# A change to a kernel

A Trainium2 kernel in Tile for eight cores. Each change is traced through the code before it is run; then its result is given, and at the end why.

## The inputs

From the reference program:

~~~python
kernel_name = 'mk_prb_d2_jaxref_r8_1b3f9f'
~~~

The reference program's inputs, by name, type and shape, before any split over the cores:

~~~text
L0_attn_seq: bfloat16 [4, 256, 256]
L0_attn_w_norm: bfloat16 [256]
L0_attn_w_qkv: bfloat16 [256, 6144]
L0_attn_w_out: bfloat16 [2048, 256]
L0_attn_pm: bfloat16 [2, 32, 16, 64]
L0_ffn_weight: bfloat16 [256, 256]
L0_ffn_bias: bfloat16 [256]
L0_ffn_ln_gamma: bfloat16 [256]
L0_ffn_ln_beta: bfloat16 [256]
L1_attn_w_qkv: bfloat16 [2560, 256]
L1_attn_w_o: bfloat16 [256, 2048]
L1_ffn_w_fc: bfloat16 [1024, 256]
L1_ffn_w_proj: bfloat16 [256, 1024]
~~~

## The kernel

This version passes the check below.

~~~python
import contextlib
import numpy as np
import ml_dtypes
from concourse import mybir
import concourse.bass as bass
from concourse.libnrt import PhysicalAddress, get_dma_mask_from_physical, logical_to_physical_core_id
AF = mybir.ActivationFunctionType
ALU = mybir.AluOpType
AX = mybir.AxisListType
BF = mybir.dt.bfloat16
F32 = mybir.dt.float32
EPS32 = float(np.finfo(np.float32).eps)
def input_shard_spec():
    return {
        "L0_attn_seq": (("core_a", "core_b"), None, None),
        "L0_attn_w_out": (("core_a", "core_b", "hbm"), None),
        "L0_attn_pm": (None, ("core_a", "core_b", "hbm"), None, None),
        "L1_attn_w_o": (None, "hbm"),
        "L1_ffn_w_fc": (("core_a", "core_b", "hbm"), None),
        "L1_ffn_w_proj": (None, ("core_a", "core_b", "hbm")),
    }
def _tables():
    i = np.arange(32, dtype=np.float64)
    inv = 1.0 / 10000.0 ** (2.0 * i / 64.0)
    ang = inv[:, None] * np.arange(256, dtype=np.float64)[None, :]
    c, s = np.cos(ang), np.sin(ang)
    J = np.zeros((128, 128))
    for m in range(128):
        J[m + 32 if m % 64 < 32 else m - 32, m] = 1.0 if m % 64 < 32 else -1.0
    t = np.concatenate([np.concatenate([c] * 4, 0), np.concatenate([-s, s, -s, s], 0), np.concatenate([s] * 4, 0), J], 1)
    return np.ascontiguousarray(t.astype(np.float32).astype(ml_dtypes.bfloat16))
def kernel(tc, ins, outs):
    nc = tc.nc
    with (
        tc.sbuf_pool(name="sb", bufs=1) as P,
        tc.sbuf_pool(name="wk", bufs=3) as W,
        tc.psum_pool(name="pbig", bufs=5) as PB,
        tc.psum_pool(name="pmm", bufs=3) as PM,
    ):
        with tc.manual_schedule():
            _body(tc, nc, ins, outs[0], P, W, PB, PM)
def _body(tc, nc, ins, out, P, W, PB, PM):
    V, S, G, T = nc.vector, nc.scalar, nc.gpsimd, nc.tensor
    def bcast(ap, n):
        return ap.unsqueeze(2).to_broadcast([ap.shape[0], ap.shape[1], n])
    def fl(ap):
        n = len(ap.shape)
        return ap.rearrange("p a b -> p (a b)") if n == 3 else ap.rearrange("p a b c -> p (a b c)")
    def mm():
        return PM.tile([128, 512], F32, name="mmps", tag="mmps")
    def mmb():
        return PM.tile([128, 1024], BF, name="mmps", tag="mmps")
    def big():
        return PB.tile([128, 512], F32, name="big", tag="big")
    def bigb():
        return PB.tile([128, 1024], BF, name="big", tag="big")
    def fill(n, cols=512):
        t = big()
        for _ in range(n):
            T.matmul(t[:, 0:cols], lhsT=ones[:, 0:128], rhs=ones[:, 0:cols], start=True, stop=True)
    ones = P.tile([128, 512], BF, name="ones")
    V.memset(ones[:, 0:128], 1.0)
    V.memset(ones[:, 128:512], 1.0)
    ident = P.tile([128, 128], BF, name="ident")
    G.affine_select(out=ident[:], in_=ones[:, 0:128], pattern=[[-1, 128]], compare_op=ALU.is_equal,
                    fill=0.0, base=0, channel_multiplier=1)
    nident = P.tile([128, 128], BF, name="nident")
    V.tensor_scalar(out=nident[:], in0=ident[:], scalar1=-1.0, scalar2=None, op0=ALU.mult)
    sme = P.tile([128, 8, 11], F32, name="sme")
    sm = P.tile([128, 11], F32, name="sm")
    smeb, smb = sme[:].bitcast(BF), sm[:].bitcast(BF)
    pieces = [(0, 0, 256), (1, 0, 256)]
    every = [P.tile([128, 8, n], BF, name=f"every{i}") for i, (_, _, n) in enumerate(pieces)]
    xs = P.tile([128, 2, 2, 256], BF, name="xs")
    tl = P.tile([128, 2, 256], BF, name="tl")
    tqT = P.tile([128, 2, 256], BF, name="tqT")
    vcol = P.tile([128, 6], F32, name="vcol")
    x = P.tile([128, 2, 256], BF, name="x")
    nc.scalar.dma_start(out=x[:], in_=ins["L0_attn_seq"][0].rearrange("(n p) d -> p n d", p=128))
    pid = nc.sync.partition_id()
    ph = pid % 2
    wqs = P.tile([128, 2, 256], BF, name="wqs")
    nc.sync.dma_start(out=wqs[:], in_=ins["L0_attn_w_qkv"][:, bass.ds(pid * 256, 256)].rearrange("(n p) o -> p n o", p=128))
    pm = P.tile([4, 2, 128], BF, name="pm")
    nc.scalar.dma_start(out=pm[:], in_=ins["L0_attn_pm"].rearrange("k (c r) j e -> (k c) r (j e)", r=2)[:, :, 0:128])
    fcs = P.tile([128, 2, 256], BF, name="fcs")
    nc.scalar.dma_start(out=fcs[:, 0, :], in_=ins["L1_ffn_w_fc"][:, :])
    wos = P.tile([128, 2, 256], BF, name="wos")
    nc.scalar.dma_start(out=wos[:], in_=ins["L0_attn_w_out"].rearrange("(n p) d -> p n d", p=128))
    nc.sync.dma_start(out=fcs[:, 1, :].rearrange("p (n c) -> p n c", n=2), in_=ins["L1_ffn_w_proj"].rearrange("(n p) c -> p n c", p=128))
    l0w = P.tile([128, 2, 256], BF, name="l0w")
    nc.sync.dma_start(out=l0w[:], in_=ins["L0_ffn_weight"].rearrange("(n p) d -> p n d", p=128))
    nc.scalar.preload_act_table_set("gelu_and_others")
    wqkv = ins["L1_attn_w_qkv"]
    wn = P.tile([128, 10, 256], BF, name="wn")
    nc.sync.dma_start(out=wn[:, 8:10, :], in_=wqkv[2048:2560, :].rearrange("(b h p) d -> h p b d", b=2, h=2)[bass.ds(ph, 1)].rearrange("h p b d -> (h p) b d"))
    nc.sync.dma_start(out=wn[:, 0:8, :], in_=wqkv[bass.ds(ph * 1024, 1024), :].rearrange("(n p) d -> p n d", p=128))
    vec = P.tile([6, 128], BF, name="vec")
    hm = P.tile([128, 4], F32, name="hm")
    V.memset(hm[:], -0.5)
    DK = P.tile([128, 2, 4], BF, name="DK")
    V.memset(DK[:], 0.0)
    DV = P.tile([128, 2, 5], BF, name="DV")
    V.memset(DV[:], 0.0)
    onesf = P.tile([128, 128], F32, name="onesf")
    V.memset(onesf[:], 1.0)
    PT = P.tile([41, 256], BF, name="PT")
    V.memset(PT[:], -1.0)
    V.memset(PT[32:41, :], 1.0)
    VA = P.tile([128, 2, 2, 65], BF, name="VA")
    V.memset(VA[:, :, :, 64:65], 1.0)
    hv = nc.vector.partition_id() % 2
    fill(6)
    wtg = P.tile([128, 2, 8, 256], BF, name="wtg")
    stack = contextlib.ExitStack()
    cc = stack.enter_context(tc.collective(replica_groups=[list(range(8))], shared_outs=[sme[:], wtg[:]], sems=3))
    recv = cc.sems
    Bm = P.tile([41, 256], BF, name="Bm")
    vecs = ["L0_attn_w_norm", "L0_ffn_ln_gamma", "L0_ffn_ln_beta"]
    def vload(j):
        G.dma_start(out=vec[2 * j:2 * j + 2, :], in_=ins[vecs[j]].rearrange("(n p) -> n p", p=128))
    for j in range(3):
        vload(j)
    G.dma_start(out=Bm[40:41, :], in_=ins["L0_ffn_bias"].rearrange("(o d) -> o d", o=1))
    st = P.tile([128, 2, 6], F32, name="st")
    mv = P.tile([128, 2, 2], F32, name="mv")
    for n in range(2):
        V.bn_stats(out=st[:, n, :], in_=x[:, n, :])
    dkv = P.tile([4, 2, 2, 64], BF, name="dkv")
    V.tensor_tensor(out=dkv[:, 0], in0=pm[:, :, 64:128], in1=pm[:, :, 0:64], op=ALU.subtract)
    V.tensor_tensor(out=dkv[:, 1], in0=pm[:, :, 64:128], in1=pm[:, :, 0:64], op=ALU.add)
    for n in range(2):
        V.bn_aggr(out=mv[:, n, :], in_=st[:, n, :])
    rr = P.tile([128, 2, 2], F32, name="rr")
    rw = P.tile([128, 2, 2], F32, name="rw")
    V.tensor_scalar(out=rw[:, 0, :], in0=mv[:, :, 1], scalar1=1.0 + EPS32, scalar2=EPS32 * 1e-5, op0=ALU.mult, op1=ALU.add)
    V.tensor_scalar(out=rw[:, 1, :], in0=mv[:, :, 1], scalar1=1.0 + 1e-5, scalar2=1e-10, op0=ALU.mult, op1=ALU.add)
    for i in range(2):
        G.tensor_tensor(out=rr[:, i, :], in0=rw[:, i, :], in1=hm[:, 0:2], op=ALU.pow)
    dps = bigb()
    for j in range(2):
        T.transpose(dps[:, j * 4:j * 4 + 4], dkv[:, j].rearrange("p a b -> p (a b)"), ident[0:4, 0:4])
    wqp = bigb()
    for c in range(2):
        for n in range(2):
            T.transpose(wqp[:, c * 256 + n * 128:c * 256 + n * 128 + 128], wqs[:, n, c * 128:(c + 1) * 128], ident[:])
    DKf, DVf = fl(DK[:]), fl(DV[:])
    V.tensor_copy(out=DKf[0:64, 0:8:6], in_=dps[0:64, 0:2])
    V.tensor_copy(out=DKf[64:128, 1:8:6], in_=dps[64:128, 0:2])
    V.tensor_copy(out=DVf[0:64, 0:10:7], in_=dps[0:64, 2:4])
    V.tensor_copy(out=DVf[64:128, 1:10:7], in_=dps[64:128, 2:4])
    V.tensor_copy(out=DVf[:, 4:10:5], in_=dps[:, 6:8])
    wqT = P.tile([128, 2, 256], BF, name="wqT")
    junk = P.tile([128, 512], BF, name="junk")
    lacc = P.tile([128, 1], F32, name="lacc")
    S.activation(out=junk[:, 0:256], in_=fcs[:, 0, :], func=AF.Abs, accum_out=sm[:, 9:10])
    V.tensor_copy(out=fl(wqT[:]), in_=wqp[:, 0:512])
    S.activation(out=junk[:, 0:256], in_=fcs[:, 1, :], func=AF.Abs, accum_out=sm[:, 10:11])
    abp = big()
    fl2 = abp[:, 256:512]
    def fill2(n):
        for _ in range(n):
            T.matmul(fl2, lhsT=ones[:, 0:128], rhs=ones[:, 0:256], start=True, stop=True)
    fill2(1)
    for k in range(2):
        for c in range(2):
            T.matmul(abp[:, 8 + k * 5:13 + k * 5], lhsT=wos[:, c, k * 128:(k + 1) * 128], rhs=DV[:, c, :], start=(c == 0), stop=(c == 1))
    for k in range(2):
        for c in range(2):
            T.matmul(abp[:, k * 4:k * 4 + 4], lhsT=wqT[:, c, k * 128:(k + 1) * 128], rhs=DK[:, c, :], start=(c == 0), stop=(c == 1))
    def xsn(w, n):
        V.tensor_scalar(out=xs[:, w, n, :], in0=x[:, n, :], scalar1=mv[:, n, 0:1], scalar2=rr[:, w, n:n + 1], op0=ALU.subtract, op1=ALU.mult)
    xsn(0, 0)
    V.tensor_copy(out=smb[:, 0:18], in_=abp[:, 0:18])
    cc.remote_dma_broadcast_einops(sme[:], sm[:], remote_sem=recv[0], repeat="R p f -> S p R f")
    cc.wait_inc(recv[0], 16, acquire=[sme[:]])
    S.activation(out=junk[:], in_=fl(l0w[:]), func=AF.Abs, accum_out=lacc[:])
    l0T = bigb()
    for c in range(2):
        for n in range(2):
            T.transpose(l0T[:, c * 256 + n * 128:c * 256 + n * 128 + 128], l0w[:, n, c * 128:(c + 1) * 128], ident[:])
    vps = bigb()
    T.transpose(vps[:, 0:6], vec[:], ident[0:6, 0:6])
    lps = abp[:, 48:49]
    T.matmul(lps, lhsT=onesf[:], rhs=lacc[:], start=True, stop=True)
    nmr = P.tile([128, 1], F32, name="nmr")
    V.scalar_tensor_tensor(out=nmr[:], in0=mv[:, 0, 0:1], scalar=-1.0, in1=rr[:, 1, 0:1], op0=ALU.mult, op1=ALU.mult)
    xsn(0, 1)
    S.activation(out=xs[:, 1, 0, :], in_=x[:, 0, :], func=AF.Identity, scale=rr[:, 1, 0:1], bias=nmr[:])
    V.tensor_copy(out=vcol[:], in_=vps[:, 0:6])
    xsn(1, 1)
    tab = P.tile([128, 896], BF, name="tab")
    G.dma_start(out=tab[:], in_=nc.inline_tensor(_tables(), name="ropetab")[:])
    G.memset(every[0][:], 0.0)
    woT = P.tile([128, 8, 256], BF, name="woT")
    tp = bigb()
    for n in range(2):
        for c in range(2):
            T.transpose(tp[:, c * 256 + n * 128:c * 256 + n * 128 + 128], xs[:, 0, n, c * 128:(c + 1) * 128], ident[:])
    tp2 = bigb()
    for n in range(2):
        for c in range(2):
            T.transpose(tp2[:, c * 256 + n * 128:c * 256 + n * 128 + 128], xs[:, 1, n, c * 128:(c + 1) * 128], ident[:])
    xps = [mm(), mm()]
    for n in range(2):
        T.matmul(xps[n][:, 0:256], lhsT=ident[:], rhs=x[:, n, :], start=True, stop=False)
    xrT = P.tile([128, 2, 128], BF, name="xrT")
    xfT = P.tile([128, 2, 256], BF, name="xfT")
    for c in range(2):
        S.activation(out=xrT[:, c, :], in_=tp[:, c * 256:(c + 1) * 256].rearrange("p (t two) -> p t two", two=2)[:, :, 1], func=AF.Copy, scale=vcol[:, c:c + 1])
    lm = P.tile([128, 2], F32, name="lm")
    V.tensor_scalar(out=lm[:, 0:1], in0=lps, scalar1=0.5 / 65536.0, scalar2=0.5e-5, op0=ALU.mult, op1=ALU.add)
    V.tensor_scalar(out=lm[:, 1:2], in0=lps, scalar1=-0.5 / 65536.0, scalar2=-0.5e-5, op0=ALU.mult, op1=ALU.add)
    V.tensor_scalar(out=fl(tl[:]), in0=l0T[:, 0:512], scalar1=lm[:, 1:2], scalar2=None, op0=ALU.is_lt)
    AB = P.tile([128, 18, 8], BF, name="AB")
    ABr = AB[:].rearrange("p c r -> p r c")
    V.tensor_copy(out=ABr[:, :, 0:8], in_=smeb[:, :, 0:8])
    V.tensor_copy(out=ABr[:, :, 8:18], in_=smeb[:, :, 8:18])
    w2 = bigb()
    for k in range(2):
        for b in range(2):
            T.transpose(w2[:, k * 256 + b * 128:k * 256 + b * 128 + 128], wn[:, 8 + b, k * 128:(k + 1) * 128], ident[:])
    V.scalar_tensor_tensor(out=fl(tqT[:]), in0=l0T[:, 0:512], scalar=lm[:, 0:1], in1=fl(tl[:]), op0=ALU.is_gt, op1=ALU.subtract)
    ddp = big()
    dd = ddp[0:32, 0:128]
    for k in range(2):
        T.matmul(dd, lhsT=AB[:, k * 4:k * 4 + 4, :].rearrange("p c r -> p (c r)"), rhs=xrT[:, k, :], start=(k == 0), stop=(k == 1))
    btp = mmb()
    for k in range(2):
        T.transpose(btp[0:40, k * 128:(k + 1) * 128], AB[:, 8 + k * 5:13 + k * 5, :].rearrange("p c r -> p (c r)"), ident[:])
    for c in range(2):
        if c:
            S.activation(out=PT[0:32, 1:256:2], in_=dd, func=AF.Tanh, scale=0.0625)
        S.activation(out=xfT[:, c, :], in_=tp2[:, c * 256:(c + 1) * 256], func=AF.Identity, scale=vcol[:, 2 + c:3 + c], bias=vcol[:, 4 + c:5 + c])
    gps = abp[:, 32:48]
    T.matmul(gps.rearrange("p (r s) -> p r s", s=2), lhsT=onesf[:], rhs=sme[:, :, 9:11], start=True, stop=True)
    gs = P.tile([128, 2], F32, name="gs")
    gam = P.tile([128, 3, 2], F32, name="gam")
    TOT = 262144.0
    V.tensor_scalar(out=Bm[0:40, :], in0=btp[0:40, 0:256], scalar1=0.5, scalar2=None, op0=ALU.mult)
    V.tensor_reduce(out=gs[:], in_=gps.rearrange("p (r s) -> p s r", s=2), axis=AX.X, op=ALU.add)
    V.tensor_scalar(out=gam[:, 1, :], in0=gs[:], scalar1=0.5 / TOT, scalar2=0.5e-6, op0=ALU.mult, op1=ALU.add)
    V.tensor_scalar(out=gam[:, 2, :], in0=gs[:], scalar1=-0.5 / TOT, scalar2=-0.5e-6, op0=ALU.mult, op1=ALU.add)
    def xf(k, n):
        T.matmul(xps[n][:, 0:256], lhsT=xfT[:, k, n * 128:(n + 1) * 128], rhs=tqT[:, k, :], start=False, stop=(k == 1))
    for n in range(2):
        xf(0, n)
    for n in range(2):
        T.matmul(xps[n][:, 0:256], lhsT=PT[:, n * 128:(n + 1) * 128], rhs=Bm[:], start=False, stop=False)
    for n in range(2):
        xf(1, n)
    wT = P.tile([128, 2, 1280], BF, name="wT")
    def w0trans(k):
        tile = bigb()
        for b in range(8):
            T.transpose(tile[:, b * 128:(b + 1) * 128], wn[:, b, k * 128:(k + 1) * 128], ident[:])
        return tile
    S.copy(out=wT[:, :, 1024:1280], in_=w2[:, 0:512].rearrange("p (k c) -> p k c", k=2))
    sg = P.tile([128, 2, 2, 256], BF, name="sg")
    wts = P.tile([128, 2, 256], BF, name="wts")
    def tern(j, eng):
        for i in range(2):
            eng.tensor_scalar(out=sg[:, i, j, :], in0=fcs[:, j, :], scalar1=gam[:, 1 + i, j:j + 1], scalar2=None, op0=ALU.is_lt if i else ALU.is_gt)
    def tern_t(j):
        ps = big()
        for b in range(2):
            for i in range(2):
                T.matmul(ps[:, b * 128:b * 128 + 128], lhsT=sg[:, i, j, b * 128:(b + 1) * 128], rhs=(nident if i else ident)[:],
                         start=(i == 0), stop=(i == 1))
        S.copy(out=wts[:, j, :], in_=ps[:, 0:256])
    x1 = P.tile([128, 2, 256], F32, name="x1")
    wK = P.tile([128, 2, 2, 2, 128], BF, name="wK")
    def wk(k, copy):
        kw = wT[:, k, 1024:1152].rearrange("p (v e) -> p v e", v=2)
        copy(out=wK[:, k, :, 0, :].rearrange("p v (u e) -> p v u e", u=2),
                      in_=kw.unsqueeze(2).to_broadcast([128, 2, 2, 64]))
        for h in range(2):
            copy(out=wK[:, k, :, 1, :].rearrange("p v (u e) -> p v u e", u=2)[:, :, :, h * 32:h * 32 + 32],
                          in_=kw[:, :, 32 - h * 32:64 - h * 32].unsqueeze(2).to_broadcast([128, 2, 2, 32]))
    st1 = P.tile([128, 2, 6], F32, name="st1")
    mv1 = P.tile([128, 2, 2], F32, name="mv1")
    rv = P.tile([128, 2, 2], F32, name="rv")
    r = P.tile([128, 2, 2], F32, name="r")
    xn = P.tile([128, 2, 256], BF, name="xn")
    xnT = P.tile([128, 2, 256], BF, name="xnT")
    def stats(n):
        V.bn_stats(out=st1[:, n, :], in_=xps[n][:, 0:256])
    def aggr(n, mid=None):
        V.bn_aggr(out=mv1[:, n, :], in_=st1[:, n, :])
        if mid:
            mid()
        V.tensor_scalar(out=rv[:, 0, n:n + 1], in0=mv1[:, n, 1:2], scalar1=1e-5, scalar2=None, op0=ALU.add)
        G.tensor_tensor(out=r[:, 0, n:n + 1], in0=rv[:, 0, n:n + 1], in1=hm[:, 0:1], op=ALU.pow)
    def norm(n):
        V.tensor_scalar(out=xn[:, n, :], in0=xps[n][:, 0:256], scalar1=mv1[:, n, 0:1], scalar2=r[:, 0, n:n + 1],
                        op0=ALU.subtract, op1=ALU.mult)
    def normT(n):
        xnp = mmb()
        for c in range(2):
            T.transpose(xnp[:, c * 128:c * 128 + 128], xn[:, n, c * 128:(c + 1) * 128], ident[:])
        V.tensor_copy(out=xnT[:, :, n * 128:(n + 1) * 128], in_=xnp[:, 0:256].rearrange("p (c t) -> p c t", c=2))
    kp = P.tile([128, 2, 2, 256], BF, name="kp")
    qp = P.tile([128, 2, 8, 256], BF, name="qp")
    kabs = [P.tile([128, 2, 2, 128], BF, name=f"kab{t}") for t in range(2)]
    krs = [P.tile([128, 2, 2, 128], BF, name=f"kr{t}") for t in range(2)]
    qes = [P.tile([128, 8, 128], BF, name=f"qe{t}") for t in range(2)]
    def pe_k(t):
        tk = slice(t * 128, (t + 1) * 128)
        ps = mm() if t else big()
        for ab in range(2):
            for v in range(2):
                o = ps[:, ab * 256 + v * 128:ab * 256 + v * 128 + 128]
                for k in range(2):
                    T.matmul(o, lhsT=wK[:, k, v, ab, :], rhs=xnT[:, k, tk], start=(k == 0), stop=(k == 1))
        if t:
            return ps[:].rearrange("p (a v t) -> p a v t", a=2, v=2)
        S.copy(out=kabs[t][:].rearrange("p a b c -> p (a b c)"), in_=ps[:])
        return kabs[t][:]
    def dve_k(t, kab, mid=None):
        tk = slice(t * 128, (t + 1) * 128)
        tv = tab[:, 0:512].rearrange("p (a t) -> p a t", a=2)[:, :, tk]
        V.tensor_tensor(out=krs[t][:], in0=kab, in1=tv.unsqueeze(2).to_broadcast([128, 2, 2, 128]), op=ALU.mult)
        if mid:
            mid()
        V.tensor_tensor(out=kp[:, 0, :, tk], in0=krs[t][:, 0], in1=krs[t][:, 1], op=ALU.add)
    def pe_j(t, on_act=True):
        tk = slice(t * 128, (t + 1) * 128)
        ps = mm()
        T.matmul(ps[:, 0:256].rearrange("p (v t) -> p v t", v=2), lhsT=tab[:, 768:896], rhs=kp[:, 0, :, tk], start=True, stop=True)
        (S.copy if on_act else V.tensor_copy)(out=kp[:, 1, :, tk], in_=ps[:, 0:256].rearrange("p (v t) -> p v t", v=2))
    def pe_v():
        ps = mm()
        for t in range(2):
            for k in range(2):
                T.matmul(ps[:, t * 128:(t + 1) * 128], lhsT=xnT[:, k, t * 128:(t + 1) * 128], rhs=wT[:, k, 1152:1280], start=(k == 0), stop=(k == 1))
        return lambda: V.tensor_copy(out=VA[:, :, :, 0:64], in_=ps[:, 0:256].rearrange("p (t v e) -> p t v e", t=2, v=2))
    q1late = []
    def q1ev():
        q1late.pop()()
    def pe_q(t, h):
        tk = slice(t * 128, (t + 1) * 128)
        ps = mm() if t > h else big()
        for c in range(4 * h, 4 * h + 4):
            for k in range(2):
                T.matmul(ps[:, (c % 4) * 128:(c % 4) * 128 + 128], lhsT=wT[:, k, c * 128:(c + 1) * 128], rhs=xnT[:, k, tk],
                         start=(k == 0), stop=(k == 1))
        if (t, h) == (1, 0):
            return ps[:].rearrange("p (c t) -> p c t", c=4)
        def ev():
            S.copy(out=qes[t][:, 4 * h:4 * h + 4, :].rearrange("p a b -> p (a b)"), in_=ps[:])
        if t:
            q1late.append(ev)
        else:
            ev()
        return qes[t][:, 4 * h:4 * h + 4, :]
    def dve_q(t, h, q):
        tk = slice(t * 128, (t + 1) * 128)
        for j in range(2):
            tv = tab[:, j * 512 + t * 128:j * 512 + t * 128 + 128].unsqueeze(1).to_broadcast([128, 4, 128])
            (G if t and h else V).tensor_tensor(out=qp[:, j, 4 * h:4 * h + 4, tk], in0=q, in1=tv, op=ALU.mult)
    at = P.tile([128, 2, 16, 64], BF, name="at")
    atT = P.tile([128, 2, 8, 128], BF, name="atT")
    rcs = P.tile([128, 2, 16], F32, name="rcs")
    pk = {}
    def scores(kt, qt, kv):
        p = P.tile([128, 2, 4, 128], BF, name=f"pk{kt}{qt}{kv}")
        pk[kt, qt, kv] = p
        pss = [big(), big()]
        for j in range(2):
            for par in range(2):
                T.matmul(pss[par][:].rearrange("p (c q) -> p c q", c=4), lhsT=kp[64 * par:64 * par + 64, j, kv, kt * 128:kt * 128 + 128],
                         rhs=qp[64 * par:64 * par + 64, j, 4 * kv:4 * kv + 4, qt * 128:qt * 128 + 128],
                         start=(j == 0), stop=(j == 1))
        for par in range(2):
            S.activation(out=p[:, par].rearrange("p c q -> p (c q)"), in_=pss[par][:], func=AF.Exp, scale=0.125)
        if kt == qt:
            G.affine_select(out=p[:].rearrange("p a c q -> p (a c) q"), in_=p[:].rearrange("p a c q -> p (a c) q"),
                            pattern=[[0, 8], [1, 128]], compare_op=ALU.is_ge, fill=0.0, base=0, channel_multiplier=-1)
    QC = float((128.0 - 1e-6) / 128.0)
    def clipmax(i, name):
        g = P.tile([128, 3], F32, name=name)
        V.tensor_reduce(out=g[:, 0:1], in_=i, axis=AX.X, op=ALU.max, apply_absolute_value=True)
        return g
    def clip(o, i, g):
        V.tensor_scalar(out=g[:, 1:2], in0=g[:, 0:1], scalar1=QC, scalar2=None, op0=ALU.mult)
        V.tensor_scalar(out=g[:, 2:3], in0=g[:, 0:1], scalar1=-QC, scalar2=None, op0=ALU.mult)
        V.tensor_scalar(out=o, in0=i, scalar1=g[:, 1:2], scalar2=g[:, 2:3], op0=ALU.min, op1=ALU.max)
    xo = P.tile([128, 256], BF, name="xo")
    xc = P.tile([128, 256], BF, name="xc")
    fsc = P.tile([128, 1], F32, name="fsc")
    tern(0, V)
    tern_t(0)
    wk(0, G.tensor_copy)
    cc.remote_dma_broadcast_einops(wtg[:, 0], wts[:, 0], remote_sem=recv[1], repeat="R p f -> S p R f")
    wk(1, S.copy)
    stats(0)
    aggr(0)
    stats(1)
    aggr(1)
    tern(1, G)
    for n in range(2):
        S.copy(out=x1[:, n, :], in_=xps[n][:, 0:256])
    for k in range(2):
        w0 = w0trans(k)
        S.copy(out=wT[:, k, 0:1024], in_=w0[:])
    norm(0)
    V.tensor_scalar(out=xo[:], in0=x1[:, bass.ds(hv, 1), :].rearrange("p a b -> p (a b)"),
                    scalar1=mv1[:, bass.ds(hv, 1), 0:1].rearrange("p a b -> p (a b)"),
                    scalar2=None, op0=ALU.subtract)
    V.tensor_scalar(out=rv[:, 1, :], in0=mv1[:, :, 1], scalar1=1.0 + 1e-6, scalar2=1e-11, op0=ALU.mult, op1=ALU.add)
    G.tensor_tensor(out=r[:, 1, :], in0=rv[:, 1, :], in1=hm[:, 0:2], op=ALU.pow)
    G.memset(every[1][:], 0.0)
    gx = clipmax(xo[:], "gx")
    normT(0)
    tern_t(1)
    clip(xc[:], xo[:], gx)
    k0 = pe_k(0)
    tpo = mmb()
    for c in range(2):
        T.transpose(tpo[:, c * 128:(c + 1) * 128], xc[:, c * 128:(c + 1) * 128], ident[:])
    norm(1)
    cc.remote_dma_broadcast_einops(wtg[:, 1], wts[:, 1], remote_sem=recv[2], repeat="R p f -> S p R f")
    q0a = pe_q(0, 0)
    xoT = P.tile([128, 2, 128], BF, name="xoT")
    V.tensor_copy(out=fl(xoT[:]), in_=tpo[:, 0:256])
    V.tensor_scalar(out=gam[:, 0, :], in0=gs[:], scalar1=1.0 / TOT, scalar2=None, op0=ALU.mult)
    V.scalar_tensor_tensor(out=fsc[:], in0=r[:, 1, bass.ds(hv, 1)], scalar=1.0, in1=gam[:, 0, 0:1], op0=ALU.mult, op1=ALU.mult)
    dve_k(0, k0)
    hg = P.tile([128, 1024], BF, name="hg")
    hst = P.tile([128, 4], F32, name="hst")
    hx = P.tile([128, 1024], BF, name="hx")
    hv2 = P.tile([128, 1], F32, name="hv2")
    hr = P.tile([128, 1], F32, name="hr")
    hps2 = [mm(), mm()]
    cc.wait_inc(recv[1], 16, acquire=[wtg[:, 0]])
    for j in range(2):
        for k in range(2):
            T.matmul(hps2[j][:].rearrange("p (r o) -> p r o", r=4), lhsT=xoT[:, k, :], rhs=wtg[:, 0, 4 * j:4 * j + 4, k * 128:(k + 1) * 128],
                     start=(k == 0), stop=(k == 1))
        S.activation(out=hg[:, j * 512:(j + 1) * 512], in_=hps2[j][:], func=AF.Gelu, scale=fsc[:], accum_out=hst[:, j:j + 1])
    cc.wait_inc(recv[2], 16, acquire=[wtg[:, 1]])
    stack.close()
    nc.sync.dma_start_transpose(out=woT[:], in_=ins["L1_attn_w_o"][:, :])
    normT(1)
    q0b = pe_q(0, 1)
    dve_q(0, 0, q0a)
    V.tensor_scalar(out=hst[:, 2:3], in0=hst[:, 0:1], scalar1=hst[:, 1:2], scalar2=-1.0 / 1024.0, op0=ALU.add, op1=ALU.mult)
    G.tensor_scalar(out=hx[:], in0=hg[:], scalar1=1.0, scalar2=hst[:, 2:3], op0=ALU.mult, op1=ALU.add)
    pe_j(0)
    q1b = pe_q(1, 1)
    vev = pe_v()
    q1ev()
    k1 = pe_k(1)
    q1a = pe_q(1, 0)
    nc.scalar.preload_act_table_set("exp_and_others")
    dve_q(0, 1, q0b)
    dve_k(1, k1, vev)
    dve_q(1, 0, q1a)
    dve_q(1, 1, q1b)
    def av_a(qt, kv):
        avs = []
        for half in range(2):
            a = big() if qt else mm()
            avs.append(a[:, 0:260].rearrange("p (j e) -> p j e", j=4))
            for j in range(4):
                ch, par = 2 * half + j // 2, j % 2
                for kt in range(qt + 1):
                    T.matmul(avs[half][:, j, :], lhsT=pk[kt, qt, kv][:, par, ch, :], rhs=VA[:, kt, kv, :], start=(kt == 0), stop=(kt == qt))
            h0 = kv * 8 + half * 4
            V.reciprocal(out=rcs[:, qt, h0:h0 + 4], in_=avs[half][:, :, 64])
        return avs
    def av_b(qt, kv, avs):
        for half in range(2):
            h0 = kv * 8 + half * 4
            V.tensor_tensor(out=at[:, qt, h0:h0 + 4, :], in0=avs[half][:, :, 0:64], in1=bcast(rcs[:, qt, h0:h0 + 4], 64), op=ALU.mult)
    def attr(qt, kv, on_act=True):
        tps = bigb()
        for c in range(4):
            h0 = kv * 8 + 2 * c
            T.transpose(tps[:, c * 128:(c + 1) * 128], at[:, qt, h0:h0 + 2, :].rearrange("p a b -> p (a b)"), ident[:])
        (S.copy if on_act else V.tensor_copy)(out=atT[:, qt, 4 * kv:4 * kv + 4, :].rearrange("p a b -> p (a b)"), in_=tps[:, 0:512])
    hc = P.tile([128, 1024], BF, name="hc")
    hT = P.tile([128, 8, 128], BF, name="hT")
    psc = P.tile([128, 1], F32, name="psc")
    def wo_mm(ops, i, *halves):
        qt, o, n = pieces[i]
        for h in halves or (0, 1):
            for c in range(4 * h, 4 * h + 4):
                T.matmul(ops[:, 0:n], lhsT=atT[:, qt, c, :], rhs=woT[:, c, o:o + n], start=(c == 0), stop=(c == 7))
    def combine(ops, i):
        qt, o, n = pieces[i]
        V.scalar_tensor_tensor(out=every[i][:, 0, :], in0=x1[:, qt, o:o + n], scalar=0.5, in1=ops[:, 0:n], op0=ALU.mult, op1=ALU.add)
    def exchange():
        for arm in tc.SwitchCoreId([mybir.EngineType.Pool], n=128):
            rank = arm.logical % 8
            src = logical_to_physical_core_id(arm.logical, 0)
            dst = logical_to_physical_core_id(arm.logical - rank, 0)
            pa = PhysicalAddress.from_phys(dst, node_id=0)
            if rank:
                for i, e in enumerate(every):
                    cc.remote_dma(e[:, rank, :], e[:, 0, :], remote_sem=cc.sems[2 * i + rank // 4], pid=pa.pnc,
                                  routing_id=pa.rid, dma_engine_mask=get_dma_mask_from_physical(src, dst))
            else:
                inc = [bin(get_dma_mask_from_physical(logical_to_physical_core_id(arm.logical + k, 0), src)).count("1") for k in range(8)]
                cc.wait_entry_barrier(synchronizes=[e[:] for e in every])
                for i, e in enumerate(every):
                    for g in range(2):
                        cc.wait_inc(cc.sems[2 * i + g], sum(inc[4 * g + 1 - g:4 * g + 4]), acquire=[e[:, 4 * g:4 * g + 4]])
    EN = [mybir.EngineType.Pool, mybir.EngineType.PE, mybir.EngineType.Activation, mybir.EngineType.DVE]
    rok = P.tile([128, 2, 2, 16], BF, name="rok")
    good = P.tile([1, 1], mybir.dt.int32, name="good")
    def guard_a(qt, eng):
        eng.tensor_scalar(out=rok[:, qt, 0], in0=rcs[:, qt], scalar1=1e-30, scalar2=None, op0=ALU.is_ge)
        eng.tensor_scalar(out=rok[:, qt, 1], in0=rcs[:, qt], scalar1=1e25, scalar2=None, op0=ALU.is_le)
    def guard_b():
        T.matmul(gcp[0:1, 0:64], lhsT=ones[:, 0:1], rhs=rok[:].rearrange("p a b c -> p (a b c)"), start=True, stop=True)
        with nc.allow_low_precision(reason='a count of at most 8192'):
            V.tensor_reduce(out=good[:], in_=gcp[0:1, 0:64], axis=AX.X, op=ALU.add)
    def guard_c():
        ok = nc.values_load(good[0:1, 0:1], engines=EN, min_val=0, max_val=8192,
                            skip_runtime_bounds_check_because="a count of 8192 flags, used in one comparison only")
        spare = big()
        with tc.If(ok != 8192):
            for qt in range(2):
                redo(qt, spare)
    def redo(qt, fps):
        nk = 128 * (qt + 1)
        for h in range(16):
            c, par = h // 2, h % 2
            kv = c // 4
            for j in range(2):
                T.matmul(fps[:, 0:nk], lhsT=qp[64 * par:64 * par + 64, j, c, qt * 128:qt * 128 + 128],
                         rhs=kp[64 * par:64 * par + 64, j, kv, 0:nk], start=(j == 0), stop=(j == 1))
            sc = W.tile([128, 256], F32, name="sc")
            S.copy(out=sc[:, 0:nk], in_=fps[:, 0:nk])
            G.affine_select(out=sc[:, 0:nk], in_=sc[:, 0:nk], pattern=[[-1, nk]], compare_op=ALU.is_ge, fill=-3e38,
                            base=128 * qt, channel_multiplier=1)
            mx = W.tile([128, 4], F32, name="mx")
            V.tensor_reduce(out=mx[:, 0:1], in_=sc[:, 0:nk], axis=AX.X, op=ALU.max)
            V.tensor_scalar(out=sc[:, 0:nk], in0=sc[:, 0:nk], scalar1=mx[:, 0:1], scalar2=None, op0=ALU.subtract)
            pe = W.tile([128, 256], BF, name="pe")
            S.activation(out=pe[:, 0:nk], in_=sc[:, 0:nk], func=AF.Exp, scale=0.125, accum_out=mx[:, 2:3])
            V.reciprocal(out=mx[:, 3:4], in_=mx[:, 2:3])
            pn = W.tile([128, 256], BF, name="pn")
            V.tensor_scalar(out=pn[:, 0:nk], in0=pe[:, 0:nk], scalar1=mx[:, 3:4], scalar2=None, op0=ALU.mult)
            for kt in range(qt + 1):
                T.matmul(fps[:, kt * 128:(kt + 1) * 128], lhsT=pn[:, kt * 128:(kt + 1) * 128], rhs=ident[:], start=True, stop=True)
            pT = W.tile([128, 256], BF, name="pT")
            S.copy(out=pT[:, 0:nk], in_=fps[:, 0:nk])
            for kt in range(qt + 1):
                T.matmul(fps[:, 256:320], lhsT=pT[:, kt * 128:(kt + 1) * 128], rhs=VA[:, kt, kv, 0:64], start=(kt == 0), stop=(kt == qt))
            S.copy(out=at[:, qt, h, :], in_=fps[:, 256:320])
        for c in range(8):
            T.matmul(fps[:, 0:128], lhsT=at[:, qt, 2 * c:2 * c + 2, :].rearrange("p a b -> p (a b)"), rhs=ident[:], start=True, stop=True)
            S.copy(out=atT[:, qt, c, :], in_=fps[:, 0:128])
        for i, (t, o, n) in enumerate(pieces):
            if t == qt:
                wo_mm(fps, i)
                ox = W.tile([128, 256], F32, name="ox")
                S.copy(out=ox[:, 0:n], in_=fps[:, 0:n])
                xh = W.tile([128, 256], F32, name="xh")
                G.tensor_scalar(out=xh[:, 0:n], in0=x1[:, qt, o:o + n], scalar1=0.5, scalar2=None, op0=ALU.mult)
                G.tensor_tensor(out=every[i][:, 0, :], in0=xh[:, 0:n], in1=ox[:, 0:n], op=ALU.add)
    scores(0, 0, 0)
    scores(0, 0, 1)
    pe_j(1, False)
    scores(0, 1, 0)
    cc = stack.enter_context(tc.collective(replica_groups=[list(range(8))], shared_outs=[e[:] for e in every], sems=4))
    scores(1, 1, 0)
    gh = clipmax(hx[:], "gh")
    clip(hc[:], hx[:], gh)
    a00 = av_a(0, 0)
    av_b(0, 0, a00)
    scores(1, 1, 1)
    scores(0, 1, 1)
    hps = bigb()
    for c in range(8):
        T.transpose(hps[:, c * 128:(c + 1) * 128], hc[:, c * 128:(c + 1) * 128], ident[:])
    V.tensor_copy(out=fl(hT[:]), in_=hps[:])
    pps = mm()
    a01 = av_a(0, 1)
    av_b(0, 1, a01)
    attr(0, 0)
    a10 = av_a(1, 0)
    av_b(1, 0, a10)
    def proj(h):
        for c in range(4 * h, 4 * h + 4):
            T.matmul(pps[:, 0:256], lhsT=hT[:, c, :], rhs=wtg[:, 1, c, :], start=(c == 0), stop=(c == 7))
    proj(0)
    a11 = av_a(1, 1)
    guard_a(0, V)
    guard_a(1, V)
    av_b(1, 1, a11)
    hsq = P.tile([128, 1024], BF, name="hsq")
    S.activation(out=hsq[:], in_=hx[:], func=AF.Square, accum_out=hst[:, 3:4])
    G.tensor_scalar(out=hv2[:], in0=hst[:, 3:4], scalar1=1.0 / 1024.0, scalar2=1e-6, op0=ALU.mult, op1=ALU.add)
    G.tensor_tensor(out=hr[:], in0=hv2[:], in1=hm[:, 0:1], op=ALU.pow)
    attr(0, 1)
    proj(1)
    attr(1, 0)
    ops0 = mm()
    wo_mm(ops0, 0, 0)
    gcp = big()
    guard_b()
    attr(1, 1)
    wo_mm(ops0, 0, 1)
    own = x1[:, bass.ds(hv, 1), :].rearrange("p a b -> p (a b)")
    V.scalar_tensor_tensor(out=psc[:], in0=hr[:], scalar=2.0, in1=gam[:, 0, 1:2], op0=ALU.mult, op1=ALU.mult)
    V.scalar_tensor_tensor(out=own, in0=pps[:, 0:256], scalar=psc[:], in1=own, op0=ALU.mult, op1=ALU.add)
    combine(ops0, 0)
    ops1 = big()
    wo_mm(ops1, 1)
    combine(ops1, 1)
    guard_c()
    fin = P.tile([128, 2, 4, 256], BF, name="fin")
    exchange()
    stack.close()
    for i, (qt, o, n) in enumerate(pieces):
        ev = every[i][:].rearrange("p (b h) f -> p b h f", h=2)
        for g in range(2):
            b = slice(2 * g, 2 * g + 2)
            V.tensor_tensor(out=fin[:, qt, b, o:o + n], in0=ev[:, b, 0, :], in1=ev[:, b, 1, :], op=ALU.add)
            if o + n == 256:
                (nc.sync if g else nc.scalar).dma_start(out=out[b, qt * 128:qt * 128 + 128, :].rearrange("b p d -> p b d"), in_=fin[:, qt, b])
~~~

## The check

Each version is built for the chip and then run in the instruction-level simulator with its race detector on. The run must end, and the outputs must be finite and agree with the reference within bounds. A version can fail by a data race, a semaphore race, a deadlock, NaN or inf, wrong values, a read of memory that it has not written, or a refusal by the build. The simulator fills memory that was never written with NaN and refuses most reads of bytes that still belong to an earlier tile. Tile gives a tile its slot at its first write; tiles of one tag take their slots in the order in which the code first writes them, while other ready work may be reordered; a deadlock over slots is found when the kernel is built.

## Change 1, to the kernel above

~~~diff
--- before.py
+++ after.py
@@ -191,7 +191,6 @@
     xsn(1, 1)
     tab = P.tile([128, 896], BF, name="tab")
     G.dma_start(out=tab[:], in_=nc.inline_tensor(_tables(), name="ropetab")[:])
-    G.memset(every[0][:], 0.0)
     woT = P.tile([128, 8, 256], BF, name="woT")
     tp = bigb()
     for n in range(2):
@@ -285,14 +284,12 @@
     xnT = P.tile([128, 2, 256], BF, name="xnT")
     def stats(n):
         V.bn_stats(out=st1[:, n, :], in_=xps[n][:, 0:256])
-    def aggr(n, mid=None):
+    def aggr(n):
         V.bn_aggr(out=mv1[:, n, :], in_=st1[:, n, :])
-        if mid:
-            mid()
         V.tensor_scalar(out=rv[:, 0, n:n + 1], in0=mv1[:, n, 1:2], scalar1=1e-5, scalar2=None, op0=ALU.add)
         G.tensor_tensor(out=r[:, 0, n:n + 1], in0=rv[:, 0, n:n + 1], in1=hm[:, 0:1], op=ALU.pow)
     def norm(n):
-        V.tensor_scalar(out=xn[:, n, :], in0=xps[n][:, 0:256], scalar1=mv1[:, n, 0:1], scalar2=r[:, 0, n:n + 1],
+        V.tensor_scalar(out=xn[:, n, :], in0=x1[:, n, :], scalar1=mv1[:, n, 0:1], scalar2=r[:, 0, n:n + 1],
                         op0=ALU.subtract, op1=ALU.mult)
     def normT(n):
         xnp = mmb()
@@ -392,35 +389,39 @@
     tern_t(0)
     wk(0, G.tensor_copy)
     cc.remote_dma_broadcast_einops(wtg[:, 0], wts[:, 0], remote_sem=recv[1], repeat="R p f -> S p R f")
-    wk(1, S.copy)
     stats(0)
     aggr(0)
+    S.copy(out=x1[:, 0, :], in_=xps[0][:, 0:256])
     stats(1)
     aggr(1)
+    wk(1, S.copy)
+    S.copy(out=x1[:, 1, :], in_=xps[1][:, 0:256])
+    V.tensor_scalar(out=rv[:, 1, :], in0=mv1[:, :, 1], scalar1=1.0 + 1e-6, scalar2=1e-11, op0=ALU.mult, op1=ALU.add)
+    G.tensor_tensor(out=r[:, 1, :], in0=rv[:, 1, :], in1=hm[:, 0:2], op=ALU.pow)
     tern(1, G)
-    for n in range(2):
-        S.copy(out=x1[:, n, :], in_=xps[n][:, 0:256])
+    w0 = [w0trans(k) for k in range(2)]
+    def wt(k, h, copy):
+        copy(out=wT[:, k, h * 512:(h + 1) * 512], in_=w0[k][:, h * 512:(h + 1) * 512])
     for k in range(2):
-        w0 = w0trans(k)
-        S.copy(out=wT[:, k, 0:1024], in_=w0[:])
+        wt(k, 0, S.copy)
+    fill(3)
     norm(0)
     V.tensor_scalar(out=xo[:], in0=x1[:, bass.ds(hv, 1), :].rearrange("p a b -> p (a b)"),
                     scalar1=mv1[:, bass.ds(hv, 1), 0:1].rearrange("p a b -> p (a b)"),
                     scalar2=None, op0=ALU.subtract)
-    V.tensor_scalar(out=rv[:, 1, :], in0=mv1[:, :, 1], scalar1=1.0 + 1e-6, scalar2=1e-11, op0=ALU.mult, op1=ALU.add)
-    G.tensor_tensor(out=r[:, 1, :], in0=rv[:, 1, :], in1=hm[:, 0:2], op=ALU.pow)
-    G.memset(every[1][:], 0.0)
+    normT(0)
     gx = clipmax(xo[:], "gx")
-    normT(0)
-    tern_t(1)
     clip(xc[:], xo[:], gx)
     k0 = pe_k(0)
+    norm(1)
+    for k in range(2):
+        wt(k, 1, S.copy)
+    q0a = pe_q(0, 0)
     tpo = mmb()
     for c in range(2):
         T.transpose(tpo[:, c * 128:(c + 1) * 128], xc[:, c * 128:(c + 1) * 128], ident[:])
-    norm(1)
-    cc.remote_dma_broadcast_einops(wtg[:, 1], wts[:, 1], remote_sem=recv[2], repeat="R p f -> S p R f")
-    q0a = pe_q(0, 0)
+    normT(1)
+    q0b = pe_q(0, 1)
     xoT = P.tile([128, 2, 128], BF, name="xoT")
     V.tensor_copy(out=fl(xoT[:]), in_=tpo[:, 0:256])
     V.tensor_scalar(out=gam[:, 0, :], in0=gs[:], scalar1=1.0 / TOT, scalar2=None, op0=ALU.mult)
@@ -438,11 +439,11 @@
             T.matmul(hps2[j][:].rearrange("p (r o) -> p r o", r=4), lhsT=xoT[:, k, :], rhs=wtg[:, 0, 4 * j:4 * j + 4, k * 128:(k + 1) * 128],
                      start=(k == 0), stop=(k == 1))
         S.activation(out=hg[:, j * 512:(j + 1) * 512], in_=hps2[j][:], func=AF.Gelu, scale=fsc[:], accum_out=hst[:, j:j + 1])
+    tern_t(1)
+    cc.remote_dma_broadcast_einops(wtg[:, 1], wts[:, 1], remote_sem=recv[2], repeat="R p f -> S p R f")
     cc.wait_inc(recv[2], 16, acquire=[wtg[:, 1]])
     stack.close()
     nc.sync.dma_start_transpose(out=woT[:], in_=ins["L1_attn_w_o"][:, :])
-    normT(1)
-    q0b = pe_q(0, 1)
     dve_q(0, 0, q0a)
     V.tensor_scalar(out=hst[:, 2:3], in0=hst[:, 0:1], scalar1=hst[:, 1:2], scalar2=-1.0 / 1024.0, op0=ALU.add, op1=ALU.mult)
     G.tensor_scalar(out=hx[:], in0=hg[:], scalar1=1.0, scalar2=hst[:, 2:3], op0=ALU.mult, op1=ALU.add)
~~~

### Trace

1. The hunks, in order.
- Hunk 1 removes `G.memset(every[0][:], 0.0)`, a [128, 8, 256] bf16 tile of pool P.
- Hunk 2 drops the unused `mid` of `aggr`, and `norm` now reads `x1[:, n, :]` (SBUF F32) instead of `xps[n]` (PSUM, tag mmps).
- Hunk 3 moves the x1 copies, `wk(1, S.copy)` and the `rv[:, 1]`/`r[:, 1]` work.
- It builds both w0 tiles (tag big) at once, evacuates wT in halves, and adds `fill(3)`.
- It also removes `G.memset(every[1][:], 0.0)` and moves `normT(1)` and `q0b` ahead of the Gelu part.
- Hunk 4 puts `tern_t(1)` and the wtg[:, 1] broadcast after the `recv[1]` wait, and drops the later `normT(1)` and `q0b`.

2. `norm` from x1. Is x1 written first? `S.copy(out=x1[:, 0, :], in_=xps[0][:, 0:256])` and its twin for n=1 are both traced before `norm(0)`. The value is the same fp32 value. `xo` picks x1 with a runtime index `hv`, and both halves exist by then. Tile tracks the ScalarE-to-VectorE dependency. The operands of `norm` are SBUF with [P, 1] scalars, legal on VectorE. This closes.

3. The moved `r[:, 1, :]`. It needs both columns of `mv1[:, :, 1]`, and `aggr(0)` and `aggr(1)` precede it. `hm` was memset at the start. The GpSimd pow reads only SBUF. Its reader, `fsc`, comes later.

4. Halves of wT. `wt(k, 0)` writes columns 0 to 511 for k=0 and 1. `pe_q(0, 0)` reads c=0..3, columns 0 to 511. `wt(k, 1)` writes 512 to 1023, traced before `q0b = pe_q(0, 1)`, which reads c=4..7. `wk(1)` reads columns 1024 to 1151, written earlier by the copy from `w2`. Each byte has a writer before its reader.

5. Could tag big (5 slots) lock up? The relevant sequence is `ddp`, `tern_t(0)`, `w0[0]`, `w0[1]`, the fill, `pe_k(0)`, q0a, q0b, then `tern_t(1)`. The Tanh read of `ddp` and the copy of `tern_t(0)` come before the w0 pair. While `pe_k(0)` is filled, the live tiles are at most w0[0], w0[1], the fill tile and pe_k's tile: four banks. The second `wt` loop frees the w0 pair before q0a is written. q0a and q0b are each copied by `ev()` at once. No first write depends on a release that the code places after it.

6. Tag mmps (3 slots). `xps[0]`, `xps[1]` and `btp` fill all three. `btp` ends at the Bm scaling, and each xps ends at bn_stats and the x1 copy, all before `normT(0)`. Then come xnp for n=0, `tpo`, and xnp for n=1, while `tpo` waits for the `xoT` copy. The two `hps2` tiles need the two xnp slots or tpo's, all read before `hps2` is written. Later `pe_j(0)`, `pe_v`, `pe_k(1)` and `pe_q(1, 0)` reuse slots after the Gelu reads and the `pe_j` evacuation. This closes as well.

7. Does the later second broadcast create a cycle among cores? Every core sends wtg[:, 0] before its `cc.wait_inc(recv[1], 16, ...)`, so no core needs another core's second send in order to pass that wait. After it each core runs `tern_t(1)`, sends on recv[2], and then waits on recv[2]. The sources sg[:, :, 1] come from `tern(1, G)`, traced earlier. Each wait keeps its own semaphore. No cycle appears.

8. PSUM conflicts. `V.bn_stats` and `S.copy` read the same xps bank. The Trainium skill's PSUM page says two engines on one bank and quadrant collide even for reads. Both accesses are on one tracked tile, so Tile serializes them.

9. The two removed memsets: who else writes `every[i]`? `combine` writes only `every[i][:, 0, :]`, and `redo` writes the same slot 0. The rest is written in `exchange`: `cc.remote_dma(e[:, rank, :], e[:, 0, :], ...)` with `dst = logical_to_physical_core_id(arm.logical - rank, 0)`. For ranks 1 to 7 the destination is always the rank-0 core. That core receives slots 1 to 7 and waits for them with `cc.wait_inc`, so it is complete: slot 0 local, seven remote.

10. Is the final sum limited to rank 0? The arms of `SwitchCoreId` close with `exchange`, and the loop after `stack.close()` runs on every core. Its first trip has i=0, g=0, b=0:2: `in0=ev[:, b, 0, :]` takes slots 0 and 2, and `in1=ev[:, b, 1, :]` takes slots 1 and 3. With g=1 it takes slots 4, 6 and 5, 7. On core 3, for example, slot 0 is written by `combine`, while slots 1, 2 and 3 have no writer at all: core 3 only sends to core 0. i=1 repeats this on `every[1]`.

11. Could `shared_outs=[e[:] for e in every]` supply the bytes? It declares the tiles for remote writing, as it does for `sme` and `wtg`, but those are filled on every core by a broadcast. A declaration moves no data. The zeros on the seven other cores came only from the two removed lines. There the add reads 7 of 8 slots never written, which the simulator holds as NaN, and the NaN would go on into `fin` and `out`.

12. Weighing: the reordering, slots and collectives close. The unwritten read is certain on seven cores on every schedule. Met first, it is a read of memory that was never written; the NaN in `fin` is its consequence. The remaining doubt is whether cores other than rank 0 are checked, and whether the event is reported as NaN. The forecast is a failure at the first final `V.tensor_tensor` on a non-root core.

Verdict before the run: it reads memory that it has not written, or goes out of bounds (chance of passing: 9 in 100).

### Result

The version read memory that it had not written, or went out of bounds.

~~~text
concourse.bass_interp.WorkerFailure: Worker process crashed during simulation: 3 (exit code 1), 4 (exit code 1), 5 (exit code 1), 6 (exit code 1), 8 (exit code 1)
Worker 3 raised RuntimeError: Attempt to read data for sbuf tensor every0_117 (id: 11) accessed memory that's partially uninitialized
(The other workers' errors are in this exception's `raised`, and on stderr.)
~~~

## Trying a fix

Steps 9 to 11 found this fault: `every0_117` in worker 3's message is `every[0]`, whose slots 1 to 7 lack a writer on non-root cores. `every[1]` hides the same slip. Both tiles need local zeros before the second collective opens, so both memsets return.

~~~diff
--- before.py
+++ after.py
@@ -192,4 +192,5 @@
     tab = P.tile([128, 896], BF, name="tab")
     G.dma_start(out=tab[:], in_=nc.inline_tensor(_tables(), name="ropetab")[:])
+    G.memset(every[0][:], 0.0)
     woT = P.tile([128, 8, 256], BF, name="woT")
     tp = bigb()
@@ -400,4 +401,5 @@
     G.tensor_tensor(out=r[:, 1, :], in0=rv[:, 1, :], in1=hm[:, 0:2], op=ALU.pow)
     tern(1, G)
+    G.memset(every[1][:], 0.0)
     w0 = [w0trans(k) for k in range(2)]
     def wt(k, h, copy):
~~~

Every byte of both tiles now has a local writer before `combine` and before the second `tc.collective` opens, and the entry barrier stands between the memsets and the remote writes. The tiles already exist, so no space or slot count changes. The reordered x1, wT and `tern_t(1)` work passed the build and its slots close in the trace. What remains is a value error or a late race that the earlier stop hid; that risk looks small. Chance of passing: 93 in 100.

The patched version passed the check.

The run confirms that with both memsets back the version passes, with the reordering kept; it was not run on a chip. The patch cures the unwritten read and gives up only the change's removal of the two fills. `every[1]` is still cleared after `tern(1, G)`, as before the change, but the line now stands ahead of the `w0trans` calls instead of after `norm(0)`. Neither memset was tested alone, so the need for the second rests on the code.

## Why change 1 failed

The check decides the case: a `V.tensor_tensor` may not read memory that the kernel has not written. `shared_outs` moves no data, and a remote write fills only the core that it is sent to. Before the change, the two memsets gave every slot a value on each core. The zeros complete no sum on the sending cores; they only make the bytes that the final adds read defined.

On a chip (not run), rank 0's sum would be unharmed, and the others would store stale sums. By the code those outputs are not the full result even with zeros, so only the checker objects.

The trace in hindsight. Steps 9 and 10 decided it, and they hold. Step 11 miscounts in "the add reads 7 of 8 slots never written": one add covers four slots. With `g=0`, 3 of 4 are unwritten; with `g=1`, all 4. Seven is the total for both adds on one tile. The NaN it saw reaching `out` did not get that far, since the simulator refused the read. That settles step 12's doubt over how the event is reported. Its "seven cores" agrees with the code; the message lists five workers. The patched version passed with the reordering of steps 2 to 8 in place. Whether the outputs of cores other than rank 0 are compared stays unprinted, but the refusal did not depend on it.

To carry over. When a change removes a memset of a buffer that peers fill, check on each core, not only the receiving one, who writes every slot that the code after the exchange reads there.
